# A change to a kernel

A Trainium2 kernel in raw Bass. Each change is traced through the code before it is run; then its result is given, and at the end why.

## The inputs

From the reference program:

~~~python
kernel_name = 'mk_conv_seq_d2_conv_nhwc128_r2_6e53fd'
~~~

The reference program's inputs, by name, type and shape:

~~~text
x: float32 [1, 256, 256, 64]
L0_conv_mask: float32 [1, 256, 256]
L0_conv_ln_w: float32 [64]
L0_conv_ln_b: float32 [64]
L0_conv_W_ap: float32 [64, 64]
L0_conv_b_ap: float32 [64]
L0_conv_W_ag: float32 [64, 64]
L0_conv_b_ag: float32 [64]
L0_conv_W_bp: float32 [64, 64]
L0_conv_b_bp: float32 [64]
L0_conv_W_bg: float32 [64, 64]
L0_conv_b_bg: float32 [64]
L0_conv_W_z: float32 [64, 64]
L0_conv_b_z: float32 [64]
L1_conv_ln1_w: float32 [64]
L1_conv_ln1_b: float32 [64]
L1_conv_left1: float32 [64, 64]
L1_conv_left2: float32 [64, 64]
L1_conv_right1: float32 [64, 64]
L1_conv_right2: float32 [64, 64]
L1_conv_ln2_w: float32 [64]
L1_conv_ln2_b: float32 [64]
L1_conv_out_w: float32 [64, 64]
L1_conv_gate: float32 [64, 64]
~~~

## The kernel

This version passes the check below. Parts that the changes do not touch are left out, as marked.

~~~python
from contextlib import ExitStack
import concourse.bass as bass
from concourse import mybir
F32 = mybir.dt.float32
BF16 = mybir.dt.bfloat16
ALU = mybir.AluOpType
ACT = mybir.ActivationFunctionType
P = 128
C = 64
N = 256
HALVES = N // P
EPS = 1e-5
ROOT_C = C ** 0.5
# ... lines 14 to 36 left out
def chunk_of(k):
# ... lines 38 to 41 left out
    elif k < 6 * CHUNKS:
# ... lines 43 to 51 left out
for _k in range(DIRECT, K_END):
    if _k < 4 * CHUNKS:
        LOAD_OF[_k] = _k
    elif _k < 6 * CHUNKS:
# ... lines 56 to 70 left out
P_LAGS = dict(stats=0, root=0, centre=0, norm=1, turn=1, turn_out=2, mix=2, spread=-1,
              gate=1, gate_out=3, scale=3, load=3, residual=4, store=5, gate_load=-3, project=0, gates=1, make=1)
LATE_Z_LAGS = dict(Z_LAGS, turn_x=4, xt=5, col=5, store=6)
LAGS = {
# ... lines 75 to 84 left out
    "p alone": dict(P_LAGS, centre=1, norm=2, turn=2, turn_out=3, mix=3, spread=0, gate=2, gate_out=3, scale=4,
                    load=3, residual=4, store=5),
}
def schedule():
# ... lines 89 to 102 left out
                {2: (0, 0, 1), 4: (0, 1, 0), 6: (0, 0, 2), 8: (0, 1, 1), 10: (0, 0, 3), 12: (0, 1, 2), 15: (0, 1, 3)})
    for n in range(STEPS):
        tick("x with chunks", X_BASE + n, [64 + 2 * n, 65 + 2 * n])
    contraction(1)
    for n in range(STEPS):
        tick("x with chunks", X_BASE + STEPS + n, [96 + 2 * n, 97 + 2 * n])
    contraction(2)
    for n in range(STEPS):
        tick("x in contraction", X_BASE + 2 * STEPS + n, unit=(3, n))
    for n in range(2 * STEPS):
        tick("x every other tick", X_BASE + 3 * STEPS + n // 2 if n % 2 == 0 else None,
             [128 + 2 * n, 129 + 2 * n], spill=(1, 0, (n - 20) // 3) if n in (20, 23, 26, 29) else None)
    contraction(4, {}, {2 * n: (1, 1, n) for n in range(4)})
    for n in range(STEPS):
        tick("p with chunks", P_BASE + n, [192 + 2 * n, 193 + 2 * n])
    contraction(5)
    for n in range(STEPS):
        tick("p with chunks", P_BASE + STEPS + n, [224 + 2 * n, 225 + 2 * n])
    contraction(6)
    for n in range(STEPS):
        tick("p in contraction", P_BASE + 2 * STEPS + n, unit=(7, n))
    tick("end")
    for n in range(STEPS):
        tick("p alone", P_BASE + 3 * STEPS + n)
    for _ in range(9):
# ... lines 128 to 134 stand in the diff
    steps, halves, of_half = {}, {}, {}
    for t, (phase, m, hs, _, _) in enumerate(TICKS):
        for stage, lag in LAGS.get(phase, {}).items():
            if stage in ("project", "gates", "make"):
                for h in hs:
                    halves.setdefault((stage, t + lag), []).append(h)
                    of_half[(stage, h)] = t + lag
            elif m is not None:
                steps.setdefault((stage, t + lag), []).append(m)
                of_half[(stage, "step", m)] = t + lag
    return steps, halves, of_half
DUE_STEPS, DUE_HALVES, TICK_OF = due_stages()
for _q in range(3):
    _ahead = next(t for t, tick in enumerate(TICKS) if tick[3] == (_q, UNITS - 4))
    for _m in range(X_BASE + _q * STEPS, X_BASE + _q * STEPS + RING):
        DUE_STEPS[("load", TICK_OF[("load", "step", _m)])].remove(_m)
        DUE_STEPS.setdefault(("load", _ahead + (_q == 0)), []).append(_m)
def due(stage, t, kinds="zxp"):
    return [m for m in DUE_STEPS.get((stage, t), []) if step(m)[0] in kinds]
def due_halves(stage, t):
    return DUE_HALVES.get((stage, t), [])
def unit_at(t):
    return TICKS[t][3] if 0 <= t < T_END else None
POOL_MASKS = 3 * C // 4
MASK_FIRST = 22
# ... lines 160 to 186 left out
    groups, before = 0, {}
# ... lines 188 to 211 left out
def triangle_layers(nc, x, mask, ln_w, ln_b, W_ap, b_ap, W_ag, b_ag, W_bp, b_bp, W_bg, b_bg,
# ... lines 213 to 219 left out
    with ExitStack() as ctx:
        def sb(name, shape, dt=F32):
            return ctx.enter_context(nc.sbuf_tensor(name, shape, dt))
        def sem(name):
            return ctx.enter_context(nc.semaphore(name))
# ... lines 225 to 255 left out
        var = sb("var", [P, 2, COLS])
        ident = sb("ident", [P, P])
        ident_b = sb("ident_b", [P, P], BF16)
        ones_b = sb("ones_b", [P, P], BF16)
        w_both = sb("w_both", [P, 2, 2, 2 * C], BF16)
        w_lhs = [sb("w_lhs0", [P, 2, 2 * C], BF16), w_both[:, :, 0]]
        w_rhs = [sb("w_rhs0", [P, 2, 2 * C], BF16), w_both[:, :, 1]]
        w_gate = sb("w_gate", [P, 2, C], BF16)
        w_out = [sb(f"w_out{n}", [P, P]) for n in range(2)]
        w_pairs = sb("w_pairs", [P, P])
        bz_rows = sb("bz_rows", [P, C], BF16)
        ln2 = sb("ln2", [P, 2])
        c_eps = sb("c_eps", [P, COLS])
        minus_half = sb("minus_half", [P, COLS])
        banks = [ctx.enter_context(nc.psum_tensor(f"bank{n}", [P, 2, 512], F32)) for n in range(2)]
        ps_t = ctx.enter_context(nc.psum_tensor("ps_t", [P, COLS // 2, P], F32))
        ps_w = ctx.enter_context(nc.psum_tensor("ps_w", [P, COLS, C], F32))
        newton_p = ps_w[:, 0:2, :].rearrange("p a c -> p (a c)")[:, 0:8 * COLS].rearrange(
            "p (n s t) -> p n s t", n=4, s=2)
        newton_b = banks[0][:, 0, 0:8 * COLS].rearrange("p (n s t) -> p n s t", n=4, s=2)
        ps_x = ctx.enter_context(nc.psum_tensor("ps_x", [P, 2, COLS, P], BF16))
        ps_g = [ps_x[:, n].bitcast(F32).rearrange("p t c -> p (t c)").rearrange(
            "p (t c) -> p t c", c=C) for n in range(2)]
        first_loaded, loaded = sem("first_loaded"), sem("loaded")
# ... lines 280 to 285 stand in the diff
        chunk_landed = [sem(f"chunk_landed{n}") for n in range(CHUNK_RING)]
        gchunk_landed = [sem(f"gchunk_landed{n}") for n in range(2)]
        gate_spread = sem("gate_spread")
        xt_stored = [sem(f"xt_stored{n}") for n in range(2)]
        col_done = sem("col_done")
        col_stored = [sem(f"col_stored{n}") for n in range(4)]
        spilled = [[sem(f"spilled{n}{kh}") for kh in range(HALVES)] for n in range(2)]
        restored = [sem(f"restored{n}") for n in range(GROUPS_C)]
        stats_done, var_done, rooted = sem("stats_done"), sem("var_done"), sem("rooted")
        newton, rooted_z = sem("newton"), sem("rooted_z")
        centred_v, centred_p = sem("centred_v"), sem("centred_p")
        normed, high_done = sem("normed"), sem("high_done")
        low_v, low_p = sem("low_v"), sem("low_p")
        x_turned, xt_done = sem("x_turned"), sem("xt_done")
        projected, gated, made = sem("projected"), sem("gated"), sem("made")
        masked_p, masked_v = sem("masked_p"), sem("masked_v")
        contracted, quad_done = sem("contracted"), sem("quad_done")
        turned, turned_out = sem("turned"), sem("turned_out")
        mixed, added = sem("mixed"), sem("added")
        gate_mm, gate_sig, scaled, summed = (sem("gate_mm"), sem("gate_sig"), sem("scaled"),
                                             sem("summed"))
        def low_by(m):
            if m < 0:
                return low_v, START
            return low_p if low_on_pool(m) else low_v, START + LOWERED[m]
        def centred_by(m):
            if m < 0:
                return centred_v, START
            return centred_p if centre_on_pool(m) else centred_v, START + CENTRED[m]
# ... lines 315 to 321 stand in the diff
            return xc[:, m % 2]
        def root_of(m):
            if by_newton(m):
                return newton_of(newton_pair(m))[:, 2 + m // 2 % 2, m % 2]
            return rstd[:, m % 2]
        scratch = quad[:, :, :].rearrange("p j c -> p (j c)")
        at = [0]
        def temp(rows, width):
            at[0] += width
            assert at[0] <= P * C
            return scratch[0:rows, at[0] - width:at[0]]
        resident = {q: memory.bitcast(BF16).rearrange("p (g j r) -> p g j r", g=GROUPS, j=P)
                    for q, memory in ((0, operand["lhs"][:, 1].rearrange("p c j -> p (c j)")), (2, scratch))}
        cols_staged = [opair[:, :, :].rearrange("p n k -> p (n k)").bitcast(BF16)]
        cols_staged += [staged[:, n] for n in range(STAGED - 1)]
        OWN_STAGED = Z_LATE
        def sig_both(s):
            return sig[:, s].rearrange("p c t -> p (c t)").rearrange("p (o c t) -> p o c t", o=2, c=C)
        def col_buffer(m):
            if m < OWN_STAGED:
                return chunk[:, (m // 2) % 2, P * COLS * (m % 2):P * COLS * (m % 2 + 1)]
            return cols_staged[(m - OWN_STAGED) % STAGED]
        sets = [
            (w_lhs[0], W_ag, W_ap, b_ag, b_ap, 0), (w_rhs[0], W_bg, W_bp, b_bg, b_bp, 0),
# ... lines 346 to 348 left out
        raw = [temp(C, C if s[2] is None else 2 * C) for s in sets]
        scaled_w = [temp(C, C if s[2] is None else 2 * C) for s in sets]
        bias_row = [temp(1, 2 * C) if s[3] is not None else None for s in sets]
        norm_w = [temp(C, 1) for _ in range(2)]
        norm_b = [temp(C, 1) for _ in range(2)]
        fold = temp(C, P)
        put_bias = [temp(C, P) for _ in range(2)]
        bz = temp(P, C)
        bz_rest = [temp(P, C) for _ in range(2)]
        bz_part = [temp(P, C // 2).bitcast(BF16) for _ in range(3)]
        prep_ps = [ps_t[:, 0], banks[0][:, 1, 0:2 * C], ps_t[:, 1], ps_t[:, 2], ps_t[:, 3]]
# ... lines 360 to 371 left out
        def set_loads(n):
            dst, wg, wv, bg, bv, layer = sets[n]
            todo = [(raw[n][:, 0:C], wg)]
            if wv is not None:
                todo.append((raw[n][:, C:2 * C], wv))
            if bg is not None:
                todo += [(bias_row[n][:, 0:C], row(bg)), (bias_row[n][:, C:2 * C], row(bv))]
            return todo
        def norm_loads(n):
            w, b = ((ln_w, ln_b), (ln1_w, ln1_b))[n]
            return [(norm_w[n], column(w)), (norm_b[n], column(b))]
        FIRST_SET, OTHER_SETS = 1, (0, 2, 3, 4)
# ... lines 384 to 387 left out
        for n, v in enumerate((ln2_w, ln2_b)):
            act_loads += [(ln2[h * C:(h + 1) * C, n:n + 1], column(v)) for h in range(2)]
        act_loads.append((bz, row(b_z).broadcast_to([P, C])))
# ... lines 391 to 394 left out
        LOADED = 16 * (len(loads) + len(act_loads) + len(loads_diag))
# ... lines 396 to 401 left out
        def _(sp):
# ... lines 403 to 415 left out
            def load_chunk(n):
# ... lines 417 to 422 left out
                elif n >= DIRECT + CHUNK_RING:
# ... lines 424 to 496 left out
            for t in range(T_END):
# ... lines 498 to 500 left out
                if t == 1:
                    for dst, src in loads:
                        sp.dma_start(dst, src).then_inc(loaded, 16)
                if t == 3:
                    sp.wait_ge(zeroed, 1)
                    for dst, src in loads_diag:
                        sp.dma_start(dst, src).then_inc(loaded, 16)
# ... lines 508 to 529 left out
        def _(pool):
            g = nc.gpsimd
            for s in (centred_p, low_p, summed, var_done, rooted):
                pool.sem_inc(s, START)
            g.memset(ident[:, :], 0.0).then_inc(idents, 1)
            for w in (*w_out, w_pairs):
                last = g.memset(w[:, :], 0.0)
            last.then_inc(zeroed, 1)
            g.memset(minus_half[:, :], -0.5)
            g.memset(c_eps[:, :], C * EPS).then_inc(idents, 1)
            g.memset(ones_b[:, :], 1.0)
            pool.wait_ge(idents, 2)
            g.affine_select(out=ident[:, :], in_=ident[:, :], compare_op=ALU.not_equal, fill=1.0,
                            base=0, pattern=[[-1, P]], channel_multiplier=1).then_inc(idents, 1)
            chain = [0]
            def link(ins):
                chain[0] += 1
                ins.then_inc(prep_p, 1)
                pool.wait_ge(prep_p, chain[0])
            g.memset(fold, 0.0)
            for put in put_bias:
                g.memset(put, 0.0)
            link(g.memset(bz_rows[:, :], 0.0))
            pool.wait_ge(idents, 3)
            for h in range(2):
                last = g.tensor_scalar(fold[:, h * C + 1:(h + 1) * C], ident[0:C, 1:C], ROOT_C, None, ALU.mult)
            link(last)
# ... lines 557 to 577 stand in the diff
                g.tensor_tensor(part, part, table[:, kh, 0:P].unsqueeze(1).broadcast_to([P, 4, P]),
                                ALU.mult).then_inc(masked_p, 1)
            def root(m):
                if m - 2 >= X_BASE:
                    pool.wait_ge(normed, after(m - 2))
                pool.wait_ge(stats_done, after(m))
                g.tensor_tensor(var[:, m % 2], stats[:, m % 4, :, 2], c_eps[:, :], ALU.add).then_inc(var_done, 1)
                pool.wait_ge(var_done, after(m - X_BASE))
                g.tensor_tensor(rstd[:, m % 2], var[:, m % 2], minus_half[:, :], ALU.pow
                                ).then_inc(rooted, 1)
            def centre(m):
                kind, _, _, c0 = step(m)
                h = m % 2
                pool.wait_ge(stats_done, after(m))
                if m - 2 >= P_BASE:
                    pool.wait_ge(turned, after(m - X_BASE - 2))
                else:
                    pool.wait_ge(*low_by(m - 2))
                if m >= LAST_BASE:
                    g.tensor_tensor(xc[:, h].rearrange("p t (g c) -> p t g c", c=CG), quadrant(7)[:, c0:c0 + COLS],
                                    stats[:, m % 4, :, 1:2].unsqueeze(3).broadcast_to([P, COLS, GROUPS_C, CG]),
                                    ALU.subtract).then_inc(centred_p, 1)
                    return
                src, lo = (quadrant(4)[:, c0:c0 + COLS], 0) if kind == "p" else (xin[:, m % RING], 1)
                g.tensor_tensor(xc[:, h, :, lo:], src[:, :, lo:],
                                stats[:, m % 4, :, 1:2].broadcast_to([P, COLS, C - lo]),
                                ALU.subtract).then_inc(centred_p, 1)
            def low(m):
                h = m % 2
                pool.wait_ge(high_done, after(m))
                g.tensor_tensor(split[:, h, :, 1, 1:], xc[:, h, :, 1:], split[:, h, :, 0, 1:],
                                ALU.subtract).then_inc(low_p, 1)
            def add_residual(m):
                pool.wait_ge(scaled, after(m - P_BASE))
                pool.wait_ge(x_landed[m % RING], 16 * (m // RING + 1))
                g.tensor_tensor(xin[:, m % RING], xin[:, m % RING], gt[:, m % 2], ALU.add
                                ).then_inc(summed, 1)
            for t in range(T_END):
                for m in due("low", t):
                    if low_on_pool(m):
                        low(m)
                for n in pool_masks_at(t):
                    mask_operand(n)
                for m in due("centre", t):
                    if centre_on_pool(m):
# ... lines 623 to 630 stand in the diff
        @block.scalar
        def _(act):
            a = nc.scalar
            for s in (high_done, xt_done, col_done, gated, quad_done, turned_out, gate_sig,
                      gate_spread):
                act.sem_inc(s, START)
            for dst, src in act_loads:
                act.dma_start(dst, src).then_inc(loaded, 16)
            act.wait_ge(idents, 3)
            def prepare_first():
                act.wait_ge(prep_p, 1)
                act.wait_ge(first_loaded, FIRST_LOADED)
                a.activation(put_bias[0][:, 0:1], norm_b[0], ACT.Copy)
                a.activation(scaled_w[FIRST_SET], raw[FIRST_SET], ACT.Copy, scale=norm_w[0]).then_inc(prep_a, 1)
# ... lines 645 to 668 stand in the diff
                act.wait_ge(made, after(h - 2))
                if together(h):
                    v = banks[s][:, :, :].rearrange("p b (t o c) -> p o c (b t)", o=2, c=2 * C)
                    a.activation(sig_both(s), v[:, :, 0:C, :], ACT.Sigmoid).then_inc(gated, 1)
                    return
                v = banks[s][:, :, :].rearrange("p b (t c) -> p c (b t)", c=2 * C)
                a.activation(sig[:, s], v[:, 0:C, :], ACT.Sigmoid).then_inc(gated, 1)
            def high(m):
                h = m % 2
                act.wait_ge(normed, after(m))
                act.wait_ge(x_turned, after(m - 2))
                a.activation(split[:, h, :, 0, 1:], normed_of(m)[:, :, 1:], ACT.Copy
                             ).then_inc(high_done, 1)
            def turn_out(m):
                o = m - X_BASE
                act.wait_ge(turned, after(o))
                act.wait_ge(mixed, after(o - pairs_of_buffers(m)))
                if o == 0:
                    act.wait_ge(col_stored[OWN_STAGED % 4], 16 * STEPS // 2)
                if m == PAIRED:
                    act.wait_ge(masked_v, 3 * UNITS)
                if m < P_BASE:
                    a.activation(opair_of(m), ps_t[:, :, :], ACT.Copy).then_inc(turned_out, 1)
                else:
                    a.activation(opair_of(m), ps_t[:, :, :], ACT.Identity, scale=ln2[:, 0:1],
                                 bias=ln2[:, 1:2]).then_inc(turned_out, 1)
            def xt_out(m):
                h, pair, q, c0 = m % 2, m // 2, m // STEPS, step(m)[3]
# ... lines 697 to 703 stand in the diff
                    dst = xt[:, pair % 2, :, COLS * h:COLS * (h + 1), :]
                    if n >= 2:
                        act.wait_ge(xt_stored[pair % 2], 16 * (n // 2))
                a.activation(dst.rearrange("p g j r -> p j g r"),
                             ps_x[:, h].rearrange("p j (g r) -> p j g r", r=GRP), ACT.Copy
                             ).then_inc(xt_done, 1)
            def col_out(m):
                act.wait_ge(x_turned, after(m))
                if m >= OWN_STAGED:
                    if m - STAGED >= OWN_STAGED:
                        act.wait_ge(col_stored[m % 4], 16 * ((m - STAGED - 2 * STEPS) // 4 + 1))
                elif m - 4 >= 2 * STEPS:
                    act.wait_ge(col_stored[m % 4], 16 * ((m - 4 - 2 * STEPS) // 4 + 1))
                else:
                    act.wait_ge(projected, after(m - 4))
                a.activation(col_buffer(m).rearrange("p (j r) -> p j r", r=P), ps_x[:, m % 2], ACT.Copy
                             ).then_inc(col_done, 1)
            def gate_out(m):
                n, h = m - P_BASE, m % 2
                act.wait_ge(gate_mm, after(n))
                act.wait_ge(summed, after(n - 2))
                if n < 2:
                    act.wait_ge(x_turned, after(P_BASE - 1))
                a.activation(gt[:, h], ps_g[h], ACT.Sigmoid).then_inc(gate_sig, 1)
            def spread_gate(m):
# ... lines 729 to 733 left out
                a.activation(by_vector(gspread[w % 2]), by_group(gchunk_of(w)), ACT.Copy).then_inc(gate_spread, 1)
            def fill_quadrant(e):
# ... lines 736 to 746 left out
                else:
                    dst = quadrant(7)[:, :, n] if q == 7 else quadrant(q)[:, :, n * CG:(n + 1) * CG]
                    src = src.rearrange("p c j -> p j c")
                a.activation(dst, src, ACT.Copy).then_inc(quad_done, 1)
            for t in range(T_END):
                unit = unit_at(t - 1)
                if unit and unit[1] % 2 and unit[0] in VECTOR_MASKS:
                    fill_quadrant(GROUPS_C * unit[0] + unit[1] // 2)
                for m in due("xt", t):
                    xt_out(m)
                for m in due("turn_out", t):
                    if m >= LAST_BASE:
                        turn_out(m)
                for m in due("gate_out", t):
                    gate_out(m)
                if unit and unit[1] % 2 and unit[0] not in VECTOR_MASKS:
                    fill_quadrant(GROUPS_C * unit[0] + unit[1] // 2)
                for m in due("col", t):
                    col_out(m)
                for h in due_halves("gates", t):
                    gates(h)
                for m in due("high", t):
                    high(m)
                if t == 0:
# ... lines 771 to 781 stand in the diff
                        turn_out(m)
                for m in due("spread", t):
                    if m % 2 == 0:
                        spread_gate(m)
        @block.vector
        def _(dve):
            v = nc.vector
            for s in (stats_done, rooted_z, centred_v, normed, low_v, made, added, scaled):
                dve.sem_inc(s, START)
            for h in range(2):
                v.memset(split[:, h, :, 0, 0:1], 1.0)
                v.memset(split[:, h, :, 1, 0:1], 0.0)
            dve.wait_ge(idents, 3)
            v.tensor_copy(ident_b[:, :], ident[:, :]).then_inc(basics, 1)
            def keep_first():
# ... lines 797 to 811 stand in the diff
                if first_after_contraction(h):
                    dve.wait_ge(contracted, after(GROUPS_BEFORE[h] - 1))
                if h // 2 == 2 * CHUNKS:
                    dve.wait_ge(spilled[0][0], 16 * 4)
                if h // 2 == 2 * CHUNKS + GROUPS:
                    dve.wait_ge(spilled[0][1], 16 * 4)
                if h // 2 == 6 * CHUNKS:
                    dve.wait_ge(spilled[1][0], 16 * 4)
                if h // 2 == 6 * CHUNKS + GROUPS:
                    dve.wait_ge(spilled[1][1], 16 * 4)
                dve.wait_ge(gated, after(h))
                if h // 2 == 4 * CHUNKS:
                    dve.wait_ge(turned, after(3 * STEPS - 1))
                if together(h):
                    v0 = GRP * group + h % 4 * (COLS // 2)
                    for o, name in enumerate(("lhs", "rhs")):
                        ps = banks[s][:, :, :].rearrange("p b (t o c) -> p o c (b t)", o=2, c=2 * C)
                        last = v.tensor_tensor(operand_of(1, name, other)[:, :, v0:v0 + COLS // 2],
                                               ps[:, o, C:2 * C, :], sig_both(s)[:, o], ALU.mult)
                    last.then_inc(made, 1)
                    return
                dst = operand_of(layer, op, other)[:, :, GRP * group + COLS * s:GRP * group + COLS * (s + 1)]
                ps = banks[s][:, :, :].rearrange("p b (t c) -> p c (b t)", c=2 * C)
                v.tensor_tensor(dst, ps[:, C:2 * C, :], sig[:, s], ALU.mult).then_inc(made, 1)
            def mask_unit(q, u):
# ... lines 837 to 843 stand in the diff
            def statistics(m):
                kind, _, _, c0 = step(m)
                h = m % 2
                dve.wait_ge(*centred_by(m - 4))
                if m - 4 < X_BASE or m - 4 >= LAST_BASE:
                    dve.wait_ge(rooted_z, after(newton_pair(m - 4)))
                elif m - 4 < LAST_BASE:
                    dve.wait_ge(var_done, after(m - 4 - X_BASE))
                if kind == "z":
                    dve.wait_ge(x_landed[m % RING], 16 * (m // RING + 1))
                if kind == "x":
                    dve.wait_ge(added, after(m - X_BASE))
                if kind == "p":
                    dve.wait_ge(quad_done, after(GROUPS_C * (5 + (m - P_BASE) // STEPS) - 1))
                for c in range(0, COLS, 2):
                    if c:
                        root_in_gap()
                    if m >= LAST_BASE:
                        src = quadrant(7)[:, c0 + c:c0 + c + 2].rearrange("p a g c -> p g c a")
                    elif kind == "p":
                        src = quadrant(4)[:, c0 + c:c0 + c + 2].rearrange("p a c -> p c a")
                    else:
                        src = xin[:, m % RING, c:c + 2, :].rearrange("p a c -> p c a")
                    last = v.bn_stats(stats[:, m % 4, c:c + 2, :].rearrange("p a s -> p (a s)"), src)
# ... lines 868 to 909 left out
                                           ).then_inc(rooted_z, 1)
            def root_in_gap():
                if unfinished:
                    pair, n = unfinished.pop()
                    root(pair, n)
                    if n < 9:
                        unfinished.append((pair, n + 1))
            def add(m):
                dve.wait_ge(mixed, after(m - X_BASE))
                dve.wait_ge(x_landed[m % RING], 16 * (m // RING + 1))
                v.tensor_tensor(xin[:, m % RING], xin[:, m % RING], ps_w[:, :, :], ALU.add
                                ).then_inc(added, 1)
            def centre(m):
                kind, _, _, c0 = step(m)
                h = m % 2
                if m - 2 >= P_BASE:
                    dve.wait_ge(turned, after(m - X_BASE - 2))
                else:
                    dve.wait_ge(*low_by(m - 2))
                dve.wait_ge(stats_done, after(m))
                src, lo = (quadrant(4)[:, c0:c0 + COLS], 0) if kind == "p" else (xin[:, m % RING], 1)
                v.tensor_tensor(xc[:, h, :, lo:], src[:, :, lo:],
                                stats[:, m % 4, :, 1:2].broadcast_to([P, COLS, C - lo]),
                                ALU.subtract).then_inc(centred_v, 1)
# ... lines 934 to 940 stand in the diff
                                root_of(m).unsqueeze(2).broadcast_to([P, COLS, C - lo]),
                                ALU.mult).then_inc(normed, 1)
            def low(m):
                h = m % 2
                dve.wait_ge(high_done, after(m))
                v.tensor_tensor(split[:, h, :, 1, 1:], normed_of(m)[:, :, 1:], split[:, h, :, 0, 1:],
                                ALU.subtract).then_inc(low_v, 1)
            def scale(m):
                n, h = m - P_BASE, m % 2
                dve.wait_ge(gate_sig, after(n))
                dve.wait_ge(mixed, after(m - X_BASE))
                v.tensor_tensor(gt[:, h], ps_w[:, :, :], gt[:, h], ALU.mult).then_inc(scaled, 1)
            for t in range(T_END):
                halves = due_halves("make", t)
                begun_earlier = [pair for pair, n in unfinished]
                root_in_gap()
                unit = unit_at(t)
                if unit and unit[0] in VECTOR_MASKS and 0 < unit[1] < UNITS - 1:
                    mask_unit(unit[0], unit[1] + 1)
                    root_in_gap()
                for h in halves[:-1]:
                    make(h)
                    root_in_gap()
                for m in due("stats", t):
# ... lines 965 to 978 left out
                for m in due("scale", t):
                    scale(m)
                    root_in_gap()
                for m in due("norm", t, "p"):
                    while unfinished and by_newton(m) and unfinished[0][0] == newton_pair(m):
                        root_in_gap()
                    normalise(m)
                    root_in_gap()
                for m in due("low", t, "z"):
                    if not low_on_pool(m):
                        low(m)
                        root_in_gap()
                for m in due("norm", t, "z"):
                    while unfinished and unfinished[0][0] == m // 2:
                        root_in_gap()
                    normalise(m)
                    root_in_gap()
                for m in due("centre", t):
                    if not centre_on_pool(m):
                        centre(m)
                for m in due("add", t):
                    add(m)
                for m in due("norm", t, "x"):
                    normalise(m)
                while unfinished and unfinished[0][0] in begun_earlier:
                    root_in_gap()
                for m in due("low", t, "x"):
                    if not low_on_pool(m):
# ... lines 1007 to 1014 stand in the diff
            for s in (x_turned, projected, contracted, turned, mixed, gate_mm):
                pe.sem_inc(s, START)
            pe.wait_ge(basics, 1)
            def prepare(n):
                w = C if sets[n][2] is None else 2 * C
                dst = prep_ps[n][:, 0:w]
                mm(dst, fold, scaled_w[n], start=True, stop=False)
                last = mm(dst, put_bias[sets[n][5]], raw[n], start=False, stop=sets[n][3] is None)
                if sets[n][3] is not None:
                    last = mm(dst, ident[0:1, :], bias_row[n], start=False, stop=True)
                return last
            def prepare_first():
                pe.wait_ge(prep_p, 3)
# ... lines 1028 to 1041 stand in the diff
                                                   mask_kj[:, ih, kh * P:(kh + 1) * P], ident[:, :])
                last.then_inc(prep_pe, 1)
            def project(h):
                k, s = h // 2, h % 2
                layer, op, kind, half, group, other = chunk_of(k)
# ... lines 1047 to 1053 stand in the diff
                elif k < DIRECT:
                    pe.wait_ge(xt_done, after(STEPS * (2 * other + 1) - 1))
                    buf = resident[2 * other]
                else:
                    n = LOAD_OF[k]
                    pe.wait_ge(chunk_landed[n % CHUNK_RING], 16 * ring_uses(n))
                    buf = chunk[:, n % CHUNK_RING]
                pe.wait_ge(made, after(h - 2))
                if first_after_contraction(h):
                    pe.wait_ge(quad_done, after(GROUPS_BEFORE[h] - 2 + s))
                if together(h):
                    ps = banks[s][:, :, :].rearrange("p b (t c) -> p (b t) c", c=4 * C)
                    for n in range(COLS // 2):
                        vec = h % 4 * (COLS // 2) + n
                        x_vec = buf.rearrange("p (j r) -> p j r", r=GRP)[:, :, vec]
                        mm(ps[:, n, :], x_vec, w_both[:, 0].rearrange("p o c -> p (o c)"), start=True, stop=False)
                        last = mm(ps[:, n, :], x_vec, w_both[:, 1].rearrange("p o c -> p (o c)"),
                                  start=False, stop=True)
                    last.then_inc(projected, 1)
                    return
                w = (w_lhs if op == "lhs" else w_rhs)[layer]
                ps = banks[s][:, :, :].rearrange("p b (t c) -> p (b t) c", c=2 * C)
                for n in range(COLS):
                    vec = COLS * s + n
                    if CHUNKS <= k < DIRECT:
                        x_vec = buf[:, group, :, vec]
                    elif kind == "row":
# ... lines 1081 to 1123 left out
            def mix(m):
# ... lines 1125 to 1127 left out
                if m < P_BASE:
# ... lines 1129 to 1131 left out
                    mm(ps_w[:, :, :], ones_b[:, :],
                       bz_rows[:, :].unsqueeze(1).broadcast_to([P, COLS, C]), start=True, stop=True)
# ... lines 1134 to 1154 left out
                    pe.wait_ge(xt_done, after(P_BASE - 1))
                pe.wait_ge(gate_spread, after(n // 2))
                pe.wait_ge(gate_sig, after(n - 2))
                for c in range(COLS):
                    x_vec = gspread[(n // 2) % 2].rearrange("p (j r) -> p j r", r=P)[:, COLS * h + c, :]
                    mm(ps_g[h][:, c, :], x_vec, w_gate[:, 0, :], start=True, stop=False)
                    last = mm(ps_g[h][:, c, :], x_vec, w_gate[:, 1, :], start=False, stop=True)
                last.then_inc(gate_mm, 1)
            for t in range(T_END):
                unit = unit_at(t)
                if unit and unit[0] in VECTOR_MASKS:
                    contract(*unit)
                for m in due("turn_x", t):
                    turn_x(m)
                for m in due("gate", t):
                    gate_product(m)
                if unit and unit[0] not in VECTOR_MASKS:
                    contract(*unit)
                for h in due_halves("project", t):
                    project(h)
                for m in due("turn", t, "x"):
                    turn(m)
                for m in due("mix", t):
                    mix(m)
                for m in due("turn", t, "p"):
# ... lines 1180 to 1188 stand in the diff
        'L0_conv_b_bg', 'L0_conv_W_z', 'L0_conv_b_z', 'L1_conv_ln1_w', 'L1_conv_ln1_b',
        'L1_conv_left1', 'L1_conv_left2', 'L1_conv_right1', 'L1_conv_right2', 'L1_conv_ln2_w',
        'L1_conv_ln2_b', 'L1_conv_out_w', 'L1_conv_gate']
_OUTS = [((1, 256, 256, 64), 'float32')]
def kernel(**inputs):
    import numpy as _np
    import concourse.bacc as _bacc
    from concourse import mybir as _mybir
    from concourse.bass_utils import run_bass_kernel_spmd as _run
    nc = _bacc.Bacc("TRN2", target_bir_lowering=False, num_devices=1, dynamic_dma_scratch_size=2048)
    arrays, args = {}, []
    for name in _INS:
        a = _np.ascontiguousarray(inputs[name])
        arrays[f"in_{name}_dram"] = a
        args.append(nc.dram_tensor(f"in_{name}_dram", a.shape, _mybir.dt.from_np(a.dtype), kind="ExternalInput").ap())
    for i, (shape, dtype) in enumerate(_OUTS):
        dt = _mybir.dt.from_np(_np.dtype(dtype))
        args.append(nc.dram_tensor(f"out_{i}_dram", shape, dt, kind="ExternalOutput").ap())
    triangle_layers(nc, *args)
    r = _run(nc, [arrays], core_ids=[0])
    got = tuple(r.results[0][f"out_{i}_dram"] for i in range(len(_OUTS)))
    return got[0]
~~~

## The check

Each version is built for the chip and then run in the instruction-level simulator with its race detector on. The run must end, and the outputs must be finite and agree with the reference within bounds. A version can fail by a data race, a semaphore race, a deadlock, NaN or inf, wrong values, a read of memory that it has not written, or a refusal by the build. The simulator fills memory that was never written with NaN and refuses most reads of bytes that still belong to an earlier tile.

## Change 1, to the kernel above

~~~diff
--- before.py
+++ after.py
@@ -128,7 +128,9 @@
         tick("end")
     return ticks
 Z_HALF, Z_LATE = 52, 56
-OTHERS_AT = 7
+OTHERS_AT = 5
+OTHERS_GAP = 3
+OTHERS_DONE = OTHERS_AT + 4 * OTHERS_GAP
 TICKS = schedule()
 T_END = len(TICKS)
 def due_stages():
@@ -280,6 +282,7 @@
         zeroed = sem("zeroed")
         idents, basics = sem("idents"), sem("basics")
         prep_p, prep_a, prep_pe = sem("prep_p"), sem("prep_a"), sem("prep_pe")
+        scaled_a, kept_a, masks_turned = sem("scaled_a"), sem("kept_a"), sem("masks_turned")
         ready = sem("ready")
         x_landed = [sem(f"x_landed{n}") for n in range(RING)]
         x_stored = [sem(f"x_stored{n}") for n in range(RING)]
@@ -315,7 +318,7 @@
         def newton_of(pair):
             return newton_p if 2 * pair < X_BASE else newton_b
         normed_p = ps_t[:, :, :].rearrange("p n (a c) -> p (n a) c", c=C)
-        NORMED_P = OTHERS_AT + 7
+        NORMED_P = OTHERS_DONE + 2
         def normed_of(m):
             if NORMED_P <= m < X_BASE and not low_on_pool(m):
                 return normed_p
@@ -557,21 +560,23 @@
             for h in range(2):
                 last = g.memset(fold[0:1, h * C + 1:(h + 1) * C], -ROOT_C)
             link(last)
-            def prepare_bias():
-                pool.wait_ge(loaded, LOADED)
-                link(g.tensor_copy(bz_part[0], bz))
-                link(g.tensor_tensor(bz_rest[0], bz, bz_part[0], ALU.subtract))
-                link(g.tensor_copy(bz_part[1], bz_rest[0]))
-                link(g.tensor_tensor(bz_rest[1], bz_rest[0], bz_part[1], ALU.subtract))
-                link(g.tensor_copy(bz_part[2], bz_rest[1]))
-                for n in range(3):
-                    last = g.tensor_copy(bz_rows[32 * n:32 * n + 1, :], bz_part[n][32 * n:32 * n + 1, :])
-                link(last)
+            def prepare_bias(n):
+                if n == 0:
+                    pool.wait_ge(loaded, LOADED)
+                if n % 2 == 0:
+                    link(g.tensor_copy(bz_part[n // 2], bz if n == 0 else bz_rest[n // 2 - 1]))
+                else:
+                    link(g.tensor_tensor(bz_rest[n // 2], bz if n == 1 else bz_rest[0], bz_part[n // 2],
+                                         ALU.subtract))
+                if n == 4:
+                    for i in range(3):
+                        last = g.tensor_copy(bz_rows[32 * i:32 * i + 1, :], bz_part[i][32 * i:32 * i + 1, :])
+                    link(last)
             def mask_operand(n):
                 kh, c = n // (C // 4) % 2, 4 * (n % (C // 4))
                 op, table = ("rhs", mask_kj) if n < 2 * C // 4 else ("lhs", mask_ki)
                 if n == 0:
-                    pool.wait_ge(prep_a, 5)
+                    pool.wait_ge(masks_turned, 1)
                 if c == 0:
                     pool.wait_ge(made, after(CHUNKS * (n // (C // 4) + 1) - 1))
                 part = operand[op][:, kh, c:c + 4, :]
@@ -623,8 +628,8 @@
                         centre(m)
                 for m in due("residual", t):
                     add_residual(m)
-                if t == OTHERS_AT + 1:
-                    prepare_bias()
+                if OTHERS_AT <= t < OTHERS_AT + 5:
+                    prepare_bias(t - OTHERS_AT)
                 for m in due("root", t):
                     if not by_newton(m):
                         root(m)
@@ -645,24 +650,23 @@
             def keep_first():
                 act.wait_ge(prep_pe, 1)
                 a.activation(sets[FIRST_SET][0][:, 0, :], prep_ps[FIRST_SET], ACT.Copy).then_inc(prep_a, 1)
-            def prepare_others():
-                act.wait_ge(loaded, LOADED)
-                a.activation(put_bias[1][:, 0:1], norm_b[1], ACT.Copy)
-                a.activation(ln2[:, 0:1], ln2[:, 0:1], ACT.Copy, scale=ROOT_C)
-                for n in OTHER_SETS:
-                    last = a.activation(scaled_w[n], raw[n], ACT.Copy, scale=norm_w[sets[n][5]])
-                last.then_inc(prep_a, 1)
-            def keep_others():
-                act.wait_ge(prep_pe, 2)
-                for n in OTHER_SETS:
-                    w = C if sets[n][2] is None else 2 * C
-                    last = a.activation(sets[n][0][:, 0, :], prep_ps[n][:, 0:w], ACT.Copy)
-                last.then_inc(prep_a, 1)
+            def prepare_other(i):
+                n = OTHER_SETS[i]
+                if i == 0:
+                    act.wait_ge(loaded, LOADED)
+                    a.activation(put_bias[1][:, 0:1], norm_b[1], ACT.Copy)
+                    a.activation(ln2[:, 0:1], ln2[:, 0:1], ACT.Copy, scale=ROOT_C)
+                a.activation(scaled_w[n], raw[n], ACT.Copy, scale=norm_w[sets[n][5]]).then_inc(scaled_a, 1)
+            def keep_other(i):
+                n = OTHER_SETS[i]
+                act.wait_ge(prep_pe, 2 + i)
+                w = C if sets[n][2] is None else 2 * C
+                a.activation(sets[n][0][:, 0, :], prep_ps[n][:, 0:w], ACT.Copy).then_inc(kept_a, 1)
             def keep_masks():
-                act.wait_ge(prep_pe, 3)
+                act.wait_ge(prep_pe, 2 + len(OTHER_SETS))
                 a.activation(mask_ki[:, 0, :], ps_t[:, 0:2, :].rearrange("p a b -> p (a b)"), ACT.Copy)
                 a.activation(mask_ki[:, 1, :], ps_t[:, 2:4, :].rearrange("p a b -> p (a b)"), ACT.Copy
-                             ).then_inc(prep_a, 1)
+                             ).then_inc(masks_turned, 1)
             def gates(h):
                 s = h % 2
                 act.wait_ge(projected, after(h))
@@ -697,7 +701,7 @@
                 n = (rows_through(m) - 1) // 2
                 act.wait_ge(x_turned, after(m))
                 if m == 2 * STEPS:
-                    act.wait_ge(ready, 2)
+                    act.wait_ge(ready, 1 + len(OTHER_SETS))
                 if q in resident:
                     dst = resident[q][:, :, c0:c0 + COLS, :]
                 else:
@@ -771,11 +775,12 @@
                     prepare_first()
                 if t == 2:
                     keep_first()
-                if t == OTHERS_AT:
-                    prepare_others()
-                if t == OTHERS_AT + 2:
-                    keep_others()
-                if t == OTHERS_AT + 4:
+                for i in range(len(OTHER_SETS)):
+                    if t == OTHERS_AT + OTHERS_GAP * i:
+                        prepare_other(i)
+                    if t == OTHERS_AT + OTHERS_GAP * i + 2:
+                        keep_other(i)
+                if t == OTHERS_DONE + 2:
                     keep_masks()
                 for m in due("turn_out", t):
                     if m < LAST_BASE:
@@ -797,15 +802,14 @@
                 w = sets[FIRST_SET][0]
                 dve.wait_ge(prep_a, 2)
                 v.tensor_tensor(w[:, 1, :], prep_ps[FIRST_SET], w[:, 0, :], ALU.subtract).then_inc(ready, 1)
-            def keep_others():
-                dve.wait_ge(prep_a, 4)
-                for n in OTHER_SETS:
-                    w = C if sets[n][2] is None else 2 * C
-                    if n == OTHER_SETS[-1]:
-                        dve.wait_ge(prep_p, 9)
-                    last = v.tensor_tensor(sets[n][0][:, 1, :], prep_ps[n][:, 0:w], sets[n][0][:, 0, :],
-                                           ALU.subtract)
-                last.then_inc(ready, 1)
+            def keep_other(i):
+                n = OTHER_SETS[i]
+                w = C if sets[n][2] is None else 2 * C
+                dve.wait_ge(kept_a, i + 1)
+                if i == len(OTHER_SETS) - 1:
+                    dve.wait_ge(prep_p, 9)
+                v.tensor_tensor(sets[n][0][:, 1, :], prep_ps[n][:, 0:w], sets[n][0][:, 0, :],
+                                ALU.subtract).then_inc(ready, 1)
             def make(h):
                 layer, op, kind, half, group, other = chunk_of(h // 2)
                 s = h % 2
@@ -837,7 +841,7 @@
                 op, low_kh, high_kh = VECTOR_MASKS[q]
                 table, half = (mask_ki, P * (q == 1)) if op == "lhs" else (mask_kj, P)
                 dve.wait_ge(made, after(2 * NEEDS[q] - 1))
-                dve.wait_ge(prep_a, 5)
+                dve.wait_ge(masks_turned, 1)
                 part = operand[op][:, low_kh:high_kh, CG // 2 * u:CG // 2 * (u + 1), :]
                 v.tensor_tensor(part, part, table[:, low_kh:high_kh, half:half + P].unsqueeze(2).broadcast_to(
                     [P, high_kh - low_kh, CG // 2, P]), ALU.mult).then_inc(masked_v, 1)
@@ -934,7 +938,7 @@
             def normalise(m):
                 h, lo = m % 2, 0 if m >= P_BASE else 1
                 if NORMED_P <= m < NORMED_P + 2:
-                    dve.wait_ge(prep_a, 5)
+                    dve.wait_ge(masks_turned, 1)
                 dve.wait_ge(*centred_by(m))
                 dve.wait_ge(*((rooted_z, after(newton_pair(m))) if by_newton(m) else (rooted, after(m - X_BASE))))
                 v.tensor_tensor(normed_of(m)[:, :, lo:], xc[:, h, :, lo:],
@@ -1007,8 +1011,9 @@
                         low(m)
                 if t == 2:
                     keep_first()
-                if t == OTHERS_AT + 2:
-                    keep_others()
+                for i in range(len(OTHER_SETS)):
+                    if t == OTHERS_AT + OTHERS_GAP * i + 3:
+                        keep_other(i)
         @block.tensor
         def _(pe):
             mm = nc.tensor.matmul
@@ -1028,14 +1033,15 @@
                 pe.wait_ge(prep_a, 1)
                 pe.wait_ge(first_loaded, FIRST_LOADED)
                 prepare(FIRST_SET).then_inc(prep_pe, 1)
-            def prepare_others():
-                pe.wait_ge(prep_a, 3)
-                pe.wait_ge(loaded, LOADED)
-                for n in OTHER_SETS:
-                    last = prepare(n)
-                last.then_inc(prep_pe, 1)
+            def prepare_other(i):
+                pe.wait_ge(scaled_a, i + 1)
+                if i == 0:
+                    pe.wait_ge(loaded, LOADED)
+                else:
+                    pe.wait_ge(ready, 1 + i)
+                prepare(OTHER_SETS[i]).then_inc(prep_pe, 1)
             def turn_masks():
-                pe.wait_ge(ready, 2)
+                pe.wait_ge(ready, 1 + len(OTHER_SETS))
                 for kh in range(HALVES):
                     for ih in range(HALVES):
                         last = nc.tensor.transpose(ps_t[:, 2 * kh + ih, :],
@@ -1047,7 +1053,7 @@
                 if h == 0:
                     pe.wait_ge(ready, 1)
                 if h == 2 * CHUNKS:
-                    pe.wait_ge(ready, 2)
+                    pe.wait_ge(ready, 1 + len(OTHER_SETS))
                 if k < CHUNKS:
                     pe.wait_ge(col_done, after(h))
                     buf = chunk[:, k % 2]
@@ -1180,9 +1186,10 @@
                     turn(m)
                 if t == 1:
                     prepare_first()
-                if t == OTHERS_AT + 1:
-                    prepare_others()
-                if t == OTHERS_AT + 4:
+                for i in range(len(OTHER_SETS)):
+                    if t == OTHERS_AT + OTHERS_GAP * i + 1:
+                        prepare_other(i)
+                if t == OTHERS_DONE + 1:
                     turn_masks()
 _INS = ['x', 'L0_conv_mask', 'L0_conv_ln_w', 'L0_conv_ln_b', 'L0_conv_W_ap', 'L0_conv_b_ap',
         'L0_conv_W_ag', 'L0_conv_b_ag', 'L0_conv_W_bp', 'L0_conv_b_bp', 'L0_conv_W_bg',
~~~

### Trace

1. Hunks in order.
- Constants: `OTHERS_AT` 7 to 5, `OTHERS_GAP = 3`, `OTHERS_DONE = 17`.
- New semaphores `scaled_a`, `kept_a`, `masks_turned`.
- `NORMED_P` 14 to 19: the step before which no normalised values go to `normed_p`, a view of `ps_t`.
- Pool `prepare_bias(n)`: one call per tick, t = 5..9; `bz`, `bz_part`, `bz_rest`, `bz_rows`, `prep_p`. `mask_operand` waits on `masks_turned`.
- ScalarE `prepare_other(i)`, `keep_other(i)`, `keep_masks`: `scaled_w`, `put_bias[1]`, `ln2`, `prep_ps`, `mask_ki`. `xt_out` waits `ready >= 5`. Ticks 5+3i, 7+3i, 19.
- VectorE `keep_other(i)` at tick 8+3i; `mask_unit` and `normalise` wait on `masks_turned`.
- TensorE `prepare_other(i)` at tick 6+3i; `turn_masks` at 18; `project` waits `ready >= 5`.

2. Counts, with `OTHER_SETS = (0, 2, 3, 4)`.
- `scaled_a`: 1, 2, 3, 4 at ticks 5, 8, 11, 14; TensorE waits `i + 1` at 6, 9, 12, 15.
- `prep_pe`: 1 from `prepare_first`, 2..5 from the sets, 6 from `turn_masks`. ScalarE waits `2 + i` = 2..5 at ticks 7, 10, 13, 16, then 6 at tick 19.
- `kept_a`: 1..4 at 7, 10, 13, 16; VectorE waits `i + 1` at 8, 11, 14, 17.
- `ready`: 1 from `keep_first`, 2..5 at 8, 11, 14, 17. TensorE waits `1 + i` = 2, 3, 4 at 9, 12, 15 and 5 at 18.
- `prep_a` now ends at 2; the remaining printed waits are for 1 and 2. Every wait for 3, 4, 5 is replaced in the diff.

Can another increment meet a wait early? Each semaphore has one incrementing engine, and each `ready` increment after the first is a link in the chain `scaled_a`, `prep_pe`, `kept_a`, `ready`, so value 1 + i names exactly set i - 1.

3. Pool chain. Three links precede the loop (`bz_rows` memset, `fold`, row 0 of `fold`), matching `pe.wait_ge(prep_p, 3)`. By hand:
- n = 0: `bz_part[0] <- bz`, 4.
- n = 1: `bz_rest[0] = bz - bz_part[0]`, 5.
- n = 2: `bz_part[1] <- bz_rest[0]`, 6.
- n = 3: `bz_rest[1] = bz_rest[0] - bz_part[1]`, 7.
- n = 4: `bz_part[2] <- bz_rest[1]`, 8, then three row copies, 9.

Operands equal the removed list, and each `link` waits on its own increment, which also gives the wait that the Trainium skill's "GPSIMD Engine Reference" requires where a Pool instruction reads partitions that a different core wrote in the preceding Pool instruction. `dve.wait_ge(prep_p, 9)` at i = 3 folds `bz_rows` into `ready = 5`. Pool waits for `LOADED` at tick 5; the loads are issued by SP at t = 1 and t = 3 and by ScalarE at its start, all earlier.

4. `put_bias[1]`: is it written before TensorE reads it? It is written only at i = 0, without an increment of its own, ahead of the `scaled_w[0]` activation that raises `scaled_a` to 1. Its readers are the layer-1 sets, behind `scaled_a >= i + 1`, an increment on a later ScalarE instruction. The Trainium skill's "PSUM — Partial Sum Buffer" states that the ScalarE queue is strict FIFO and that an increment attached to an engine instruction fires at its completion. The memset by Pool is covered by `act.wait_ge(prep_p, 1)` in `prepare_first`. `raw[n]` for i > 0 sits behind `pe.wait_ge(loaded, LOADED)` at i = 0 on the same sequencer.

5. The bank of `ps_t`. Shape `[P, COLS // 2, P]` with indices 0..3 gives COLS = 8 and 4 × 128 × 4 = 2048 bytes, one bank. `prep_ps[0]`, `[2]`, `[3]`, `[4]` are `ps_t[:, 0..3]`, all in it. With the sets staggered, can TensorE write set i while another engine reads set i - 1 in that bank?
- Set 0: TensorE writes at 6 (`prep_pe = 2`); ScalarE reads after `prep_pe >= 2`; VectorE reads after `kept_a >= 1`, so never beside ScalarE; `ready = 2`.
- Set 2 at tick 9: `pe.wait_ge(ready, 1 + i)` = 2 holds the write until both readers are done.
- Set 4 at tick 15: waits for 4, raised by the VectorE read of set 3.
- ScalarE reading set i needs `prep_pe >= 2 + i`, which follows `ready >= 1 + i`.

That wait serialises the bank. `start=True` of a later set clears written-bits, not data, and each group of two or three matmuls is issued back to back, so no open group loses its bits.

6. Masks. `turn_masks` writes all four slices after `ready >= 5`; `keep_masks` reads after `prep_pe >= 6` and raises `masks_turned` on its second activation. Pool's `mask_operand(0)` and `mask_unit` wait for 1, the only increment.

7. `normed_p` is another user of the bank. Steps m < 19 use `xc[:, m % 2]`, the printed fallback of `normed_of`. `normalise(19)` and `normalise(20)` wait `masks_turned >= 1`; later ones follow on the VectorE queue. Does a write to `normed_p` come before 19? `NORMED_P <= m` excludes it. Steps 14..18 now normalise in place in `xc`; `centre(m)` waits `low_by(m - 2)` before rewriting that half, `low(m)` waits `high_done`, and `high(m)` waits `normed`, all independent of `NORMED_P`.

8. Can that wait close a cycle? `keep_masks` comes late in ScalarE's tick 19. ScalarE's earlier work in ticks up to 19 must not need `normalise(19)`: `high(19)` does. Step 19 starts no earlier than its own tick plus lag, and `high` follows `norm`. The margin `NORMED_P` minus the `keep_masks` tick was 14 − 11 = 3 and is now 19 − 19 = 0. `Z_LAGS` and the first ticks of `schedule` are left out, so the tick of `high(19)` cannot be computed; a cycle needs it at tick 19 or earlier, since `high` precedes `keep_masks` within a tick. The VectorE `keep_other(3)` at the end of tick 17 likewise must precede `normalise(19)`.

9. Later consumers of `ready >= 5`, raised at tick 17. `project(2 * CHUNKS)` and `xt_out(2 * STEPS)` must fall after it. The schedule's x phase begins at half 64, and `Z_HALF, Z_LATE = 52, 56` count z steps well past 17. `xt_out` at `2 * STEPS` overwrites `scratch`, which holds `raw`, `scaled_w` and `bz_part`; `ready = 5` follows the last TensorE read of those and `prep_p = 9`. `MASK_FIRST = 22` lies after tick 19; `pool_masks_at` is left out.

10. Legality: no operand changes engine or memory, Pool touches SBUF only, three semaphores are added, and no buffer grows.

11. Weighing. The four chains count out, and values are computed by the same instructions in the same order. The riskiest new access is TensorE's write of set i into `ps_t` beside the readers of set i − 1, closed by `pe.wait_ge(ready, 1 + i)`. The open point is the narrowed margin of step 8, a possible deadlock that no printed line shows. The forecast is a pass.

Verdict before the run: it passes the check (chance of passing: 77 in 100).

### Result

The version passed the check.

## Why change 1 passed

A near version failed with a data race:

~~~text
PsumBankConflict: PSUM bank conflict (core 0): PE WRITE(ps_t) and the earlier DVE READ(ps_t) both use PSUM bank 4, partitions 0-31, and nothing orders them: the earlier instruction is DVE instruction #119 and engine PE is only synchronized with DVE instructions through #117.
Prior Instruction I-5671 : DVE TensorTensor wait:S[kept_a]>=1 out=[dt.bfloat16@w_lhs0_set+128:[[256, 128], [1, 128]]] in=[dt.float32@ps_t_set:[[512, 128], [1, 128]], dt.bfloat16@w_lhs0_set:[[256, 128], [1, 128]]] op=AluOpType.subtract  update:S[ready]++1
[cut]
~~~

From that version to this one (the hunks that bear on the fault; 7 others are left out):

~~~diff
--- before.py
+++ after.py
@@ -1037,4 +1038,6 @@
                 if i == 0:
                     pe.wait_ge(loaded, LOADED)
+                else:
+                    pe.wait_ge(ready, 1 + i)
                 prepare(OTHER_SETS[i]).then_inc(prep_pe, 1)
             def turn_masks():
~~~

The change staggers four weight sets through one PSUM bank. `prep_ps[0]`, `[2]`, `[3]` and `[4]` are `ps_t[:, 0]` to `ps_t[:, 3]`: 4 × 128 × 4 = 2048 bytes per partition. The Trainium skill's "PSUM — Partial Sum Buffer" gives the deciding rule: two engines must not touch the same bank and quadrant at once, even on disjoint columns. In the original kernel the batch protected this: all sets were written before `prep_pe` reached 2, and `turn_masks` waited on `ready >= 2`.

With staggering, TensorE writes set i while VectorE may still read set i − 1. The added `pe.wait_ge(ready, 1 + i)` orders them, because `ready` rises on VectorE's subtract, which follows ScalarE's copy through `kept_a`.

The near version lacks that wait. Its message names the earlier access: the VectorE subtract that waits on `kept_a >= 1`, writes `w_lhs0` and raises `ready`, which is `keep_other(0)`. The TensorE instruction is cut from the message; it is likely a matmul of `prepare_other(1)` into `ps_t[:, 1]`, ordered there by `scaled_a >= 2` and not by `ready`. `OTHERS_GAP = 3` places VectorE's read (tick 8) ahead of the waiting write (tick 9). Neither version was run on a chip.

The trace in hindsight. Step 5 decided it: it sized `ps_t` as one bank and closed the write of set i against the readers of set i − 1 with `pe.wait_ge(ready, 1 + i)`, the line the near version lacks. Step 10 is false where it says that no operand changes memory: with `NORMED_P` moved from 14 to 19, `normed_of(m)` for steps 14 to 18 (those not `low_on_pool`) moves from `normed_p` in PSUM to `xc` in SBUF, the move that step 7 itself describes. Step 9 backs `project(2 * CHUNKS)` with half 64, which is the wrong half: the schedule's halves end at 255 and `make` tests `h // 2 == 6 * CHUNKS`, so `2 * CHUNKS` cannot be 64; half 64 fits `h // 2 == 2 * CHUNKS`, and the wait at `h == 2 * CHUNKS` falls on an earlier half. The pass settles step 8's doubt in the simulator: the margin of 19 − 19 = 0 between `NORMED_P` and `keep_masks` closes no cycle; the lags deciding that are left out. Step 5 inferred COLS = 8, which fits the message's 512-element `ps_t` row. Step 9 rested on left-out lines for the ticks of `project(2 * CHUNKS)` and `xt_out` and for `pool_masks_at`.

To carry over. When a batched sequence of write, copy and subtract through slices of one PSUM tensor is split into per-item stages, add up whether the slices share a bank, and check that each new TensorE write waits on the last reader of the previous item, not just on its own inputs.
